# A change to a kernel

A Trainium2 kernel in Tile for eight cores. Each change is traced through the code before it is run; then its result is given, and at the end why.

## The inputs

From the reference program:

~~~python
kernel_name = 'mk_xattn_ffn_d1_seqx_r4_c6ec25'
~~~

The reference program's inputs, by name, type and shape, before any split over the cores:

~~~text
x: bfloat16 [16, 128, 256]
ctx_1024: bfloat16 [16, 128, 256]
L0_xattn_wqg: bfloat16 [256]
L0_xattn_bqg: bfloat16 [256]
L0_xattn_wkg: bfloat16 [256]
L0_xattn_bkg: bfloat16 [256]
L0_xattn_wvg: bfloat16 [256]
L0_xattn_bvg: bfloat16 [256]
L0_xattn_wql: bfloat16 [256]
L0_xattn_bql: bfloat16 [256]
L0_xattn_wkl: bfloat16 [256]
L0_xattn_bkl: bfloat16 [256]
L0_xattn_wvl: bfloat16 [256]
L0_xattn_bvl: bfloat16 [256]
L0_xattn_wp: bfloat16 [256]
L0_xattn_bp: bfloat16 [256]
L0_ffn_gate_w: bfloat16 [256, 8]
L0_ffn_w1: bfloat16 [8, 256, 1024]
L0_ffn_b1: bfloat16 [8, 1024]
L0_ffn_w2: bfloat16 [8, 1024, 256]
L0_ffn_b2: bfloat16 [8, 256]
~~~

## The kernel

This version passes the check below.

~~~python
import concourse.bass as bass
import concourse.tile as tile
from concourse import mybir
from concourse.libnrt import PhysicalAddress, get_dma_mask_from_physical, logical_to_physical_core_id
BF = mybir.dt.bfloat16
F16 = mybir.dt.float16
F32 = mybir.dt.float32
I32 = mybir.dt.int32
ALU = mybir.AluOpType
ACTF = mybir.ActivationFunctionType
AX = mybir.AxisListType
ET = mybir.EngineType
def input_shard_spec():
    ax = ("core_a", "core_b", "hbm")
    return {"x": (ax, None, None), "ctx_1024": (ax, None, None)}
def kernel(tc, ins, outs):
    nc = tc.nc
    P = 128
    x, ctx, out = ins["x"], ins["ctx_1024"], outs[0]
    L = lambda n: ins["L0_xattn_" + n]
    row = lambda ap: ap[:].unsqueeze(0)
    V, A, G, T, S = nc.vector, nc.scalar, nc.gpsimd, nc.tensor, nc.sync
    with (
        tc.sbuf_pool(name="const", bufs=1) as cp,
        tc.sbuf_pool(name="wk", bufs=1) as wp,
        tc.sbuf_pool(name="wgt", bufs=1) as wg,
        tc.sbuf_pool(name="hp", bufs=2) as hp,
        tc.psum_pool(name="pa", bufs=3) as pa,
        tc.psum_pool(name="ph", bufs=3) as ph,
        tc.psum_pool(name="po_", bufs=2) as pp,
        tc.manual_schedule(engines={ET.PE, ET.Activation, ET.DVE, ET.Pool, ET.SP}),
    ):
        def bank(shape, dt, name, pool=None):
            pool = pool or pa
            return pool.tile(shape, dt, name=name, tag="bank")
        xs = wp.tile([P, 2, 256], BF, name="xs")
        cs = wp.tile([P, 2, 256], BF, name="cs")
        wq = cp.tile([P, 2, 256], BF, name="wq")
        krow = cp.tile([P, 2, 2, 256], BF, name="krow")
        brow = cp.tile([P, 2, 256], BF, name="brow")
        vv = cp.tile([5, 256], BF, name="vv")
        wpr = cp.tile([1, 256], BF, name="wpr")
        gw = cp.tile([P, 2, 8], BF, name="gw")
        b1r = cp.tile([64, 128], BF, name="b1r")
        b2r = cp.tile([8, 256], BF, name="b2r")
        w1t = [wg.tile([P, 2, 1024], BF, name=f"w1_{e}") for e in range(8)]
        w2t = [wg.tile([P, 8, 256], BF, name=f"w2_{e}") for e in range(8)]
        def load_w(i):
            e, j = i // 4, i % 4
            if j < 2:
                S.dma_start(out=w1t[e][:, j, :], in_=ins["L0_ffn_w1"][e, j * 128:(j + 1) * 128, :])
            else:
                k = j - 2
                S.dma_start(out=w2t[e][:, 4 * k:4 * k + 4, :], in_=ins["L0_ffn_w2"][e, k * 512:(k + 1) * 512, :].rearrange("(t p) d -> p t d", p=P))
        vrow = lambda i: vv[i:i + 1, :]
        A.preload_act_table_set("natural_log_exp_and_others")
        S.dma_start(out=xs[:], in_=x[:, :, :].rearrange("b n c -> n b c"))
        A.dma_start(out=cs[:], in_=ctx[:, :, :].rearrange("b n c -> n b c"))
        bro = lambda n: row(L(n)).to_broadcast([P, 256])
        S.dma_start(out=krow[:, 0, 0, :], in_=bro("wkg"))
        A.dma_start(out=wq[:, 0, :], in_=bro("wqg"))
        S.dma_start(out=krow[:, 0, 1, :], in_=bro("wkl"))
        A.dma_start(out=wq[:, 1, :], in_=bro("wql"))
        S.dma_start(out=gw[:], in_=ins["L0_ffn_gate_w"][:, :].rearrange("(k p) e -> p k e", p=P))
        S.dma_start(out=wpr[:], in_=row(L("wp")))
        for i, n in ((1, "wvg"), (3, "bvg"), (0, "bp")):
            S.dma_start(out=vrow(i), in_=row(L(n)))
        ident = cp.tile([P, P], BF, name="ident")
        V.memset(ident[:], 0.0)
        G.affine_select(out=ident[:], in_=ident[:], compare_op=ALU.not_equal, fill=1.0, base=0, pattern=[[-1, P]], channel_multiplier=1)
        for i, n in ((0, "bqg"), (1, "bql")):
            G.dma_start(out=brow[:, i, :], in_=bro(n))
        for i, n in ((0, "bkg"), (1, "bkl")):
            G.dma_start(out=krow[:, 1, i, :], in_=bro(n))
        for i, n in ((2, "wvl"), (4, "bvl")):
            G.dma_start(out=vrow(i), in_=row(L(n)))
        for i in range(3):
            load_w(i)
        S.dma_start(out=b1r[:], in_=ins["L0_ffn_b1"][:, :].rearrange("e (t f) -> (e t) f", f=128))
        load_w(3)
        load_w(4)
        S.dma_start(out=b2r[:], in_=ins["L0_ffn_b2"][:, :])
        for i in range(5, 32):
            load_w(i)
        tri = cp.tile([P, P], BF, name="tri")
        ones = cp.tile([P, P], BF, name="ones")
        tie = cp.tile([1, 2, 8], BF, name="tie")
        epsc = cp.tile([P, 1], F32, name="epsc")
        aTb = [wp.tile([P, 4, P], BF, name=f"aTb{b}") for b in range(2)]
        V.memset(ones[:], 1.0)
        V.memset(epsc[:], 1e-5)
        ci = wp.tile([1, 12], I32, name="ci")
        for i, c in enumerate((1, 2, 256)):
            V.memset(ci[0:1, 8 + i:9 + i], c)
        co = wp.tile([1, 8], I32, name="co")
        pre = [wp.tile([P, 2, 12], BF, name=f"pre{i}") for i in range(3)]
        for t in pre:
            V.memset(t[:], 0.0)
        gz = cp.tile([P, 2, 2, 2, 8], BF, name="gz")
        V.memset(gz[:], 0.0)
        for b in range(2):
            V.memset(aTb[b][:], 0.0)
        i64 = cp.tile([P, 64], BF, name="i64")
        ctp = bank([P, 2, 2, 128], BF, "ctp")
        xtp = bank([P, 2, 2, 128], BF, "xtp")
        warm = [bank([P, 4, 128], F32, "warm0")]
        def keep_warm(n):
            for _ in range(n):
                T.matmul(warm[-1][:, 0, :], lhsT=ones[:], rhs=ones[:], start=True, stop=True)
        st = wp.tile([P, 2, 6], F32, name="st")
        mv = wp.tile([P, 2, 2], F32, name="mv")
        rs = wp.tile([P, 2], F32, name="rs")
        q0 = wp.tile([P, 2, 256], BF, name="q0")
        qq = wp.tile([P, 2, 2, 256], BF, name="qq")
        kk = [wp.tile([P, 2, 256], BF, name=f"kk{b}") for b in range(2)]
        gmean = cp.tile([P, 8], F32, name="gmean")
        gwc = cp.tile([P, 2, 8], F32, name="gwc")
        wp2 = cp.tile([P, 2], F32, name="wp2")
        xT = wp.tile([P, 2, 2, 128], BF, name="xT")
        cT = wp.tile([P, 2, 2, 128], BF, name="cT")
        colp = bank([P, 12], F32, "colp", ph)
        for b in range(2):
            V.bn_stats(out=st[:, b, :], in_=xs[:, b, :])
            V.bn_aggr(out=mv[:, b, :], in_=st[:, b, :])
            A.activation(out=rs[:, b:b + 1], in_=mv[:, b, 1:2], func=ACTF.Ln, bias=epsc[:], scale=1.0)
            A.activation(out=rs[:, b:b + 1], in_=rs[:, b:b + 1], func=ACTF.Exp, scale=-0.5)
        def mk_kk(eng, b, g):
            eng.tensor_tensor(out=kk[b][:, g, :], in0=cs[:, b, :], in1=krow[:, 0, g, :], op=ALU.mult)
        def mk_q0(b):
            V.tensor_scalar(out=q0[:, b, :], in0=xs[:, b, :], scalar1=mv[:, b, 0:1], scalar2=rs[:, b:b + 1], op0=ALU.subtract, op1=ALU.mult)
        def mk_qq(b, g):
            V.tensor_tensor(out=qq[:, b, g, :], in0=q0[:, b, :], in1=wq[:, g, :], op=ALU.mult)
        mk_kk(G, 1, 0)
        mk_kk(V, 0, 0)
        mk_q0(0)
        mk_kk(V, 0, 1)
        mk_qq(0, 0)
        mk_qq(0, 1)
        mk_q0(1)
        mk_kk(V, 1, 1)
        mk_qq(1, 0)
        mk_qq(1, 1)
        for h in range(2):
            for b in range(2):
                T.transpose(ctp[:, h, b, :], cs[:, b, h * 128:(h + 1) * 128], ident[:])
        for h in range(2):
            for b in range(2):
                T.transpose(xtp[:, h, b, :], xs[:, b, h * 128:(h + 1) * 128], ident[:])
        A.copy(out=cT[:], in_=ctp[:])
        A.copy(out=xT[:], in_=xtp[:])
        scs = [bank([P, 4, 64], F32, f"sc{b}", ph) for b in range(2)]
        begun = {}
        def sc_mm(b, bq, bk, gs=(0, 1), stop=False):
            for g in gs:
                for p in range(2):
                    for u in range(2):
                        c = p * 128 + u * 64
                        lt = brow[:, g, c:c + 64] if bq else qq[:, b, g, c:c + 64]
                        rt = krow[:, 1, g, c:c + 64] if bk else kk[b][:, g, c:c + 64]
                        T.matmul(scs[b][u * 64:(u + 1) * 64, g * 2 + p, :], lhsT=lt, rhs=rt, start=(b, u) not in begun, stop=(stop and g == 1 and p == 1), skip_group_check=True)
                        begun[b, u] = True
        for b in range(2):
            sc_mm(b, True, True)
        sc_mm(0, True, False)
        for g in range(2):
            sc_mm(0, False, True, (g,))
            sc_mm(0, False, False, (g,), stop=True)
        sc_mm(1, True, False)
        for h in range(2):
            T.matmul(colp[:, 8 + h:9 + h], lhsT=wpr[0:1, h * 128:(h + 1) * 128], rhs=ones[0:1, 0:1], start=True, stop=True)
        for k in range(2):
            T.matmul(colp[:, 0:8], lhsT=ones[:], rhs=gw[:, k, :], start=(k == 0), stop=(k == 1))
        for g in range(2):
            sc_mm(1, False, True, (g,))
            sc_mm(1, False, False, (g,), stop=True)
        colb = bank([P, 2, 6], BF, "colb", pp)
        for h in range(2):
            T.transpose(colb[:, h, 0:5], vv[:, h * 128:(h + 1) * 128], ident[0:5, 0:5])
        mxs = [wp.tile([P, 2, 4], F32, name=f"mx{b}") for b in range(2)]
        def row_max(b):
            V.tensor_reduce(out=mxs[b][:, 0, :], in_=scs[b][:], axis=AX.X, op=ALU.max)
        def neg_max(b):
            V.tensor_scalar(out=mxs[b][:, 1, :], in0=mxs[b][:, 0, :], scalar1=-1.0 / 16.0, scalar2=None, op0=ALU.mult)
        row_max(0)
        V.tensor_scalar(out=gmean[:], in0=colp[:, 0:8], scalar1=1.0 / 256.0, scalar2=None, op0=ALU.mult)
        neg_max(0)
        A.activation(out=wp2[:], in_=colp[:, 8:10], func=ACTF.Copy, scale=2.0)
        V.tensor_tensor(out=gwc[:], in0=gw[:], in1=gmean[:].unsqueeze(1).to_broadcast([P, 2, 8]), op=ALU.subtract)
        G.tensor_tensor(out=i64[:], in0=ident[:, 0:64], in1=ident[:, 64:128], op=ALU.add)
        tiei = cp.tile([1, 2, 8], F32, name="tiei")
        G.iota(tiei[:], pattern=[[0, 2], [1, 8]], base=0, channel_multiplier=0, allow_small_or_imprecise_dtypes=True)
        G.tensor_scalar(out=tie[:], in0=tiei[:], scalar1=-1e-30, scalar2=None, op0=ALU.mult)
        gh = cp.tile([P, 2, 2, 8], BF, name="gh")
        gwp = cp.tile([P, 2, 8], F32, name="gwp")
        gph = cp.tile([P, 2, 2, 8], BF, name="gph")
        G.tensor_copy(out=gh[:, 0, :, :], in_=gwc[:])
        G.tensor_tensor(out=gh[:, 1, :, :], in0=gwc[:], in1=gh[:, 0, :, :], op=ALU.subtract)
        G.tensor_tensor(out=gwp[:], in0=gwc[:], in1=wp2[:].unsqueeze(2).to_broadcast([P, 2, 8]), op=ALU.mult)
        G.tensor_copy(out=gph[:, 0, :, :], in_=gwp[:])
        G.tensor_tensor(out=gph[:, 1, :, :], in0=gwp[:], in1=gph[:, 0, :, :], op=ALU.subtract)
        for u in range(2):
            G.tensor_copy(out=gz[u * 64:(u + 1) * 64, u, :, :, :], in_=gph[u * 64:(u + 1) * 64, :, :, :])
        w64 = cp.tile([P, 2, 64], BF, name="w64")
        for p in range(2):
            A.activation(out=w64[:, p, :], in_=i64[:], func=ACTF.Copy, scale=wp2[:, p:p + 1])
        vT = {(g, h): wp.tile([P, 2, 128], BF, name=f"vT{g}{h}") for g in range(2) for h in range(2)}
        exs = [wp.tile([P, 4, 64], F32, name=f"ex{b}") for b in range(2)]
        sms = [wp.tile([P, 4], F32, name=f"sm{b}") for b in range(2)]
        ats = [wp.tile([P, 4, 64], BF, name=f"at{b}") for b in range(2)]
        rcs = [wp.tile([P, 4], F32, name=f"r{b}") for b in range(2)]
        dif = wp.tile([P, 4, 64], F32, name="dif")
        vcol = cp.tile([P, 2, 6], F32, name="vcol")
        bpc = cp.tile([P, 2], BF, name="bpc")
        def recip(b, js):
            V.reciprocal(out=rcs[b][:, js], in_=sms[b][:, js])
        def norm_a(b, js):
            V.tensor_tensor(out=ats[b][:, js, :], in0=exs[b][:, js, :], in1=rcs[b][:, js].unsqueeze(2).to_broadcast([P, 2, 64]), op=ALU.mult)
        ja, jb = slice(0, 2), slice(2, 4)
        def mk_vT(eng, g, h):
            eng.tensor_scalar(out=vT[g, h][:], in0=cT[:, h, :, :], scalar1=vcol[:, h, 1 + g:2 + g], scalar2=vcol[:, h, 3 + g:4 + g], op0=ALU.mult, op1=ALU.add)
        row_max(1)
        V.tensor_copy(out=vcol[:, :, 0:5], in_=colb[:, :, 0:5])
        V.tensor_tensor(out=dif[:], in0=scs[1][:], in1=mxs[1][:, 0, :].unsqueeze(2).to_broadcast([P, 4, 64]), op=ALU.subtract)
        for j in range(4):
            A.activation(out=exs[0][:, j, :], in_=scs[0][:, j, :], func=ACTF.Exp, scale=1.0 / 16.0, bias=mxs[0][:, 1, j:j + 1], accum_out=sms[0][:, j:j + 1])
        A.activation(out=exs[1][:], in_=dif[:], func=ACTF.Exp, scale=1.0 / 16.0)
        V.tensor_copy(out=bpc[:], in_=colb[:, :, 0])
        recip(0, ja)
        mk_vT(V, 0, 0)
        norm_a(0, ja)
        recip(0, jb)
        mk_vT(V, 1, 0)
        norm_a(0, jb)
        V.tensor_reduce(out=sms[1][:], in_=exs[1][:], axis=AX.X, op=ALU.add)
        recip(1, slice(0, 4))
        norm_a(1, ja)
        norm_a(1, jb)
        mk_vT(G, 0, 1)
        A.activation(out=vT[1, 1][:], in_=cT[:, 1, :, :], func=ACTF.Identity, scale=vcol[:, 1, 2:3], bias=vcol[:, 1, 4:5])
        iotap1 = cp.tile([P, 512], F16, name="iotap1")
        G.affine_select(out=tri[:], in_=ones[:], compare_op=ALU.is_ge, fill=0.0, base=0, pattern=[[1, P]], channel_multiplier=-1)
        G.iota(iotap1[:], pattern=[[1, 512]], base=1, channel_multiplier=0, allow_small_or_imprecise_dtypes=True)
        yT = wp.tile([P, 2, 768], BF, name="yT")
        yl = [wp.tile([P, 2, 256], BF, name=f"yl{i}") for i in range(2)]
        for t in yl:
            G.memset(t[:], 0.0)
        zps = bank([P, 2, 8], F32, "zps", ph)
        T.matmul(zps[:], lhsT=ones[0:1, :], rhs=tie[:], start=True, stop=False, skip_group_check=True)
        for b in range(2):
            for p in range(2):
                for l in range(2):
                    T.matmul(zps[:, b, :], lhsT=xT[:, p, b, :], rhs=gh[:, l, p, :], start=False, stop=False, skip_group_check=True)
                    T.matmul(zps[:, b, :], lhsT=bpc[:, p:p + 1].to_broadcast([P, P]), rhs=gh[:, l, p, :], start=False, stop=False, skip_group_check=True)
        pos = []
        def po_pre(b):
            po = bank([P, 256], F32, f"po{b}", pp)
            T.matmul(po[:], lhsT=ident[:], rhs=xs[:, b, :], start=True, stop=False, skip_group_check=True)
            T.matmul(po[:], lhsT=ones[0:1, :], rhs=vv[0:1, :], start=False, stop=False, skip_group_check=True)
            pos.append(po)
        po_pre(0)
        po_pre(1)
        wps, whi = [None] * 2, [None] * 2
        atps = [[None] * 2 for _ in range(2)]
        def w_mm(b):
            wps[b] = bank([P, 4, 2, 8], F32, f"wps{b}")
            for j in range(4):
                for u in range(2):
                    T.matmul(wps[b][u * 64:(u + 1) * 64, j, :, :], lhsT=ats[b][:, j, :], rhs=gz[:, u, :, j % 2, :], start=(j == 0), stop=(j == 3), skip_group_check=True)
        def tr_mm(b):
            atps[b] = [bank([P, 4, 64], F32, f"atp{b}{u}") for u in range(2)]
            for j in range(4):
                for u in range(2):
                    sl = slice(u * 64, (u + 1) * 64)
                    T.matmul(atps[b][u][sl, j, :], lhsT=ats[b][sl, j, :], rhs=w64[sl, j % 2, :], start=True, stop=True)
        def a_ev(b):
            if b == 0:
                A.copy(out=aTb[b][0:64, :, 0:64], in_=atps[b][0][0:64, :, :])
            else:
                V.tensor_copy(out=aTb[b][0:64, :, 0:64], in_=atps[b][0][0:64, :, :])
            A.copy(out=aTb[b][64:128, :, 64:128], in_=atps[b][1][64:128, :, :])
        def w_ev(b):
            whi[b] = wp.tile([P, 4, 8], BF, name=f"whi{b}")
            with nc.allow_low_precision(reason="sum of two fp32, rounded once"):
                V.tensor_reduce(out=whi[b][:], in_=wps[b][:].rearrange("p j l e -> p j e l"), axis=AX.X, op=ALU.add)
        def z_mm(b):
            for j in range(4):
                g, p = j // 2, j % 2
                T.matmul(zps[:, b, :], lhsT=vT[g, p][:, b, :], rhs=whi[b][:, j, :], start=False, stop=(j == 3), skip_group_check=True)
        def po_mm(b):
            for p in range(2):
                for g in range(2):
                    T.matmul(pos[b][:, p * 128:(p + 1) * 128], lhsT=vT[g, p][:, b, :], rhs=aTb[b][:, g * 2 + p, :], start=False, stop=(p == 1 and g == 1), skip_group_check=True)
        m8 = wp.tile([P, 2, 8], F32, name="m8")
        msk = wp.tile([P, 2, 8], BF, name="msk")
        st2 = wp.tile([P, 2, 6], F32, name="st2")
        mv2 = wp.tile([P, 2, 2], F32, name="mv2")
        rs2 = wp.tile([P, 2], F32, name="rs2")
        nmr = wp.tile([P, 2], F32, name="nmr")
        xn = wp.tile([P, 2, 256], BF, name="xn")
        tr_mm(0)
        w_mm(0)
        a_ev(0)
        w_ev(0)
        tr_mm(1)
        w_mm(1)
        po_mm(0)
        a_ev(1)
        w_ev(1)
        z_mm(0)
        V.bn_stats(out=st2[:, 0, :], in_=pos[0][:])
        po_mm(1)
        z_mm(1)
        V.max(out=m8[:, 0, :], in_=zps[:, 0, :])
        V.bn_aggr(out=mv2[:, 0, :], in_=st2[:, 0, :])
        A.activation(out=rs2[:, 0:1], in_=mv2[:, 0, 1:2], func=ACTF.Ln, bias=epsc[:], scale=1.0)
        A.activation(out=rs2[:, 0:1], in_=rs2[:, 0:1], func=ACTF.Exp, scale=-0.5)
        b1p = bank([P, 64], BF, "b1p", ph)
        T.transpose(b1p[:], b1r[:], ident[0:64, 0:64])
        cum = bank([P, 3, 8], F32, "cum")
        warm.append(bank([P, 4, 128], F32, "warm1"))
        V.bn_stats(out=st2[:, 1, :], in_=pos[1][:])
        V.max(out=m8[:, 1, :], in_=zps[:, 1, :])
        V.bn_aggr(out=mv2[:, 1, :], in_=st2[:, 1, :])
        for b in range(2):
            V.tensor_scalar(out=msk[:, b, :], in0=zps[:, b, :], scalar1=m8[:, b, 1:2], scalar2=None, op0=ALU.is_ge)
        V.scalar_tensor_tensor(out=nmr[:, 0:1], in0=mv2[:, 0, 0:1], scalar=-1.0, in1=rs2[:, 0:1], op0=ALU.mult, op1=ALU.mult)
        keep_warm(4)
        T.matmul(cum[:, 0, :], lhsT=tri[:], rhs=msk[:, 0, :], start=True, stop=False, skip_group_check=True)
        T.matmul(cum[:, 1, :], lhsT=ones[:], rhs=msk[:, 0, :], start=False, stop=False, skip_group_check=True)
        T.matmul(cum[:, 2, :], lhsT=ones[:], rhs=msk[:, 0, :], start=False, stop=False, skip_group_check=True)
        T.matmul(cum[:, 1, :], lhsT=tri[:], rhs=msk[:, 1, :], start=False, stop=False, skip_group_check=True)
        T.matmul(cum[:, 2, :], lhsT=ones[:], rhs=msk[:, 1, :], start=False, stop=True, skip_group_check=True)
        A.activation(out=rs2[:, 1:2], in_=mv2[:, 1, 1:2], func=ACTF.Ln, bias=epsc[:], scale=1.0)
        A.activation(out=rs2[:, 1:2], in_=rs2[:, 1:2], func=ACTF.Exp, scale=-0.5)
        A.activation(out=xn[:, 0, :], in_=pos[0][:], func=ACTF.Identity, scale=rs2[:, 0:1], bias=nmr[:, 0:1])
        b1c = cp.tile([P, 64], F32, name="b1c")
        A.copy(out=b1c[:], in_=b1p[:])
        A.preload_act_table(ACTF.Gelu)
        V.tensor_scalar(out=ci[0:1, 0:8], in0=cum[0:1, 2, :], scalar1=1.0, scalar2=None, op0=ALU.max)
        pos1 = wp.tile([P, 2, 8], F32, name="pos1")
        V.tensor_tensor(out=pos1[:], in0=cum[:, 0:2, :], in1=msk[:], op=ALU.mult)
        prs, xcs = {}, {}
        def mk_pr(e):
            prs[e] = hp.tile([P, 2, 256], BF, name="pr", bufs=5)
            for b in range(2):
                V.tensor_scalar(out=prs[e][:, b, :], in0=iotap1[:, 0:256], scalar1=pos1[:, b, e:e + 1], scalar2=None, op0=ALU.is_equal)
        mk_pr(0)
        V.tensor_scalar(out=xn[:, 1, :], in0=pos[1][:], scalar1=mv2[:, 1, 0:1], scalar2=rs2[:, 1:2], op0=ALU.subtract, op1=ALU.mult)
        t1 = wp.tile([P, 2, 8], F32, name="t1")
        for i in range(3):
            src = msk[:] if i == 0 else pre[i - 1][:, :, 4:12]
            sh = 1 << i
            if i == 0:
                G.tensor_copy(out=pre[2][:, :, 4:12], in_=msk[:])
                G.tensor_tensor(out=pre[0][:, :, 5:12], in0=msk[:, :, 0:7], in1=pre[2][:, :, 3:10], op=ALU.add)
            elif i == 1:
                G.tensor_tensor(out=pre[1][:, :, 4:12], in0=pre[0][:, :, 4:12], in1=pre[0][:, :, 2:10], op=ALU.add)
            else:
                G.tensor_tensor(out=pre[2][:, :, 4:12], in0=pre[1][:, :, 4:12], in1=pre[1][:, :, 0:8], op=ALU.add)
        V.tensor_tensor(out=t1[:], in0=zps[:], in1=m8[:, :, 0:1].to_broadcast([P, 2, 8]), op=ALU.is_ge)
        SR = {}
        for key, eng, et in (("pe", T, ET.PE), ("dve", V, ET.DVE), ("act", A, ET.Activation)):
            _, v = nc.values_load_multi_w_load_instructions(ci[0:1, 0:11], engines=[et], min_val=1, max_val=256,
                                                            skip_runtime_bounds_check_because="counts of 256 tokens, each expert at most once per token")
            r1, r2, r256 = v[8:11]
            un = (r1, r1)
            shp = [[(r1, v[i]), un, un, un] for i in range(8)]
            if key == "dve":
                shp = [[(r1, v[i]), (r256, r2), un, un] for i in range(8)]
            regs = [eng.shape_register(i) for i in range(len(shp))]
            SR[key] = (regs, shp)
        def set_regs(key, eng, groups):
            regs, shp = SR[key]
            for i in groups:
                eng.move_shape(regs[4 * i:4 * i + 4], shp[4 * i:4 * i + 4])
        set_regs("pe", T, (0,))
        set_regs("dve", V, (0, 1))
        set_regs("act", A, (0, 1))
        pe, ac, dv = (SR[k][0] for k in ("pe", "act", "dve"))
        dz = wp.tile([P, 2], F32, name="dz")
        G.tensor_tensor(out=dz[:], in0=m8[:, :, 0], in1=m8[:, :, 1], op=ALU.subtract)
        G.tensor_tensor(out=dz[:], in0=dz[:], in1=rs2[:], op=ALU.mult)
        th = wp.tile([P, 2], F32, name="th")
        A.activation(out=th[:], in_=dz[:], func=ACTF.Tanh, scale=0.5)
        wch = wp.tile([P, 2, 2], F32, name="wch")
        for c in range(2):
            G.tensor_scalar(out=wch[:, :, c], in0=th[:], scalar1=0.5 - c, scalar2=0.5, op0=ALU.mult, op1=ALU.add)
        oh = wp.tile([P, 2, 2, 8], F32, name="oh")
        G.tensor_copy(out=oh[:, :, 0, :], in_=t1[:])
        G.tensor_tensor(out=oh[:, :, 1, :], in0=msk[:], in1=t1[:], op=ALU.subtract)
        gp = bank([P, 3, 8], F32, "gp")
        gs = wp.tile([P, 2, 2], F32, name="gs")
        ogs = wp.tile([P, 2, 2, 8], F32, name="ogs")
        pwb = [wp.tile([P, 512], BF, name=f"pwb{b}") for b in range(2)]
        pwa = [[wp.tile([P, 512], BF, name=f"pwa{b}{c}") for c in range(2)] for b in range(2)]
        comb = wp.tile([P, 2, 8], BF, name="comb")
        ow = wp.tile([P, 2, 2, 8], F32, name="ow")
        offs = []
        def gp_mm():
            for b in range(2):
                T.matmul(gp[:, b, :], lhsT=tri[:], rhs=msk[:, b, :], start=(b == 0), stop=False, skip_group_check=True)
            T.matmul(gp[:, 1, :], lhsT=ones[:], rhs=msk[:, 0, :], start=False, stop=False, skip_group_check=True)
            for j in range(3):
                for b in range(2):
                    T.matmul(gp[:, j, :], lhsT=ones[:], rhs=pre[2][:, b, 4:12], start=False, stop=(j == 2 and b == 1), skip_group_check=True)
        def mk_off():
            V.tensor_scalar(out=co[:], in0=gp[0:1, 2, :], scalar1=512.0, scalar2=None, op0=ALU.min)
            V.tensor_tensor(out=ogs[:], in0=oh[:], in1=gp[:, 0:2, :].unsqueeze(2).to_broadcast([P, 2, 2, 8]), op=ALU.mult)
            for et in (ET.Pool, ET.DVE):
                _, v = nc.values_load_multi_w_load_instructions(co[0:1, :], engines=[et], min_val=0, max_val=512,
                                                                skip_runtime_bounds_check_because="clamped to 512")
                offs.append(v)
            V.tensor_reduce(out=gs[:], in_=ogs[:], axis=AX.X, op=ALU.add)
        def mk_pwa(b, c):
            (V, G)[c].tensor_scalar(out=pwa[b][c][:], in0=iotap1[:], scalar1=gs[:, b, c:c + 1], scalar2=wch[:, b, c:c + 1], op0=ALU.is_equal, op1=ALU.mult)
        def mk_pwb(b):
            V.tensor_tensor(out=pwb[b][:], in0=pwa[b][0][:], in1=pwa[b][1][:], op=ALU.add)
        def mk_comb():
            G.tensor_tensor(out=ow[:], in0=oh[:], in1=wch[:].unsqueeze(3).to_broadcast([P, 2, 2, 8]), op=ALU.mult)
            G.tensor_tensor(out=comb[:], in0=ow[:, :, 0, :], in1=ow[:, :, 1, :], op=ALU.add)
        hTs, pws, ys = {}, {}, {}
        def disp(e):
            xcp = bank([P, 2, 256], F32, "xcp")
            for k in range(2):
                for b in range(2):
                    T.matmul(xcp[:, k, :].shape_from_register(pe[e]), lhsT=xn[:, b, k * 128:(k + 1) * 128], rhs=prs[e][:, b, :].shape_from_register(pe[e]), start=(b == 0), stop=(b == 1))
            xcs[e] = hp.tile([P, 2, 256], BF, name="xc", bufs=3)
            if e == 1:
                mk_pr(2)
            V.tensor_copy(out=xcs[e][:].shape_from_register(dv[e]), in_=xcp[:].shape_from_register(dv[e]))
        def fc1(e, pairs):
            if e not in hTs:
                hTs[e] = hp.tile([P, 8, 256], BF, name="hT")
            for f2 in pairs:
                hb = bank([P, 2, 256], F32, "hb", ph)
                for i in range(2):
                    f = 2 * f2 + i
                    for k in range(2):
                        T.matmul(hb[:, i, :].shape_from_register(pe[e]), lhsT=w1t[e][:, k, f * 128:(f + 1) * 128],
                                 rhs=xcs[e][:, k, :].shape_from_register(pe[e]), start=(k == 0), stop=(k == 1))
                for i in range(2):
                    f = 2 * f2 + i
                    A.activation(out=hTs[e][:, f, :].shape_from_register(ac[e]), in_=hb[:, i, :].shape_from_register(ac[e]), func=ACTF.Gelu,
                                 bias=b1c[:, e * 8 + f:e * 8 + f + 1])
        def fc2(e):
            yb = bank([P, 2, 256], F32, "yb")
            for f in range(8):
                for k in range(2):
                    T.matmul(yb[:, k, :].shape_from_register(pe[e]), lhsT=w2t[e][:, f, k * 128:(k + 1) * 128],
                             rhs=hTs[e][:, f, :].shape_from_register(pe[e]), start=(f == 0 and k == 0), stop=(f == 7), skip_group_check=True)
            V.tensor_copy(out=yl[e % 2][:].shape_from_register(dv[e]), in_=yb[:].shape_from_register(dv[e]))
            eng = G if e < 7 else V
            eng.tensor_copy(out=yT[:, :, bass.ds(offs[eng is V][e], 256)], in_=yl[e % 2][:])
        def ptp(q):
            pt = bank([P, 256], BF, "ptp")
            for b in range(2):
                T.transpose(pt[:, b * 128:(b + 1) * 128], pwb[b][:, q * 128:(q + 1) * 128], ident[:])
            pws[q] = wp.tile([P, 256], BF, name=f"pw{q}")
            V.tensor_copy(out=pws[q][:], in_=pt[:])
        def trans(q):
            yp = bank([P, 256], BF, "yp")
            for k in range(2):
                T.transpose(yp[:, k * 128:(k + 1) * 128], yT[:, k, q * 128:(q + 1) * 128], ident[:])
            ys[q] = wp.tile([P, 256], BF, name=f"y{q}")
            if q % 2 == 0:
                V.tensor_copy(out=ys[q][:], in_=yp[:])
            else:
                A.copy(out=ys[q][:], in_=yp[:])
        def comb_mm(q):
            for b in range(2):
                T.matmul(pos[b][:], lhsT=pws[q][:, b * 128:(b + 1) * 128], rhs=ys[q][:], start=False, stop=(q == 3), skip_group_check=True)
        disp(0)
        mk_pr(1)
        set_regs("pe", T, (1,))
        fc1(0, (0, 1, 2))
        gp_mm()
        mk_off()
        disp(1)
        fc1(0, (3,))
        for e in range(8):
            if e < 7:
                fc1(e + 1, (0, 1, 2))
            if e + 2 < 8:
                disp(e + 2)
            if e < 2:
                for b in range(2):
                    mk_pwa(b, 1 - e)
            if e == 2:
                mk_comb()
                for b in range(2):
                    mk_pwb(b)
            if e < 7:
                fc2(e)
                fc1(e + 1, (3,))
            else:
                trans(0)
                trans(1)
                for b in range(2):
                    T.matmul(pos[b][:], lhsT=cTs[:, b, :], rhs=b2r[:], start=False, stop=False, skip_group_check=True)
                comb_mm(0)
                comb_mm(1)
                fc2(e)
            if e == 0:
                mk_pr(3)
            if 2 < e < 7:
                ptp(e - 3)
            if e == 5:
                cbT = bank([8, 2, 128], BF, "cbT")
                for b in range(2):
                    T.transpose(cbT[:, b, :], comb[:, b, :], ident[:])
                cTs = wp.tile([8, 2, 128], BF, name="cTs")
                V.tensor_copy(out=cTs[:], in_=cbT[:])
            if e + 4 < 8:
                mk_pr(e + 4)
        trans(2)
        trans(3)
        comb_mm(2)
        comb_mm(3)
        mine = wp.tile([P, 2, 256], BF, name="mine")
        groups = ((1, 2), (3, 4), (5, 6), (7,))
        slot = {r: (g, i) for g, rs_ in enumerate(groups) for i, r in enumerate(rs_)}
        every = [wp.tile([P, len(rs_), 512], BF, name=f"every{g}") for g, rs_ in enumerate(groups)]
        V.tensor_copy(out=mine[:, 0, :], in_=pos[0][:])
        A.copy(out=mine[:, 1, :], in_=pos[1][:])
        with tc.collective(replica_groups=[list(range(8))], shared_outs=[t[:] for t in every], sems=len(groups)) as cc:
            for arm in tc.SwitchCoreId([ET.Pool, ET.SP, ET.Activation], n=128):
                r = arm.logical % 8
                phys = [logical_to_physical_core_id(arm.logical - r + i, arm.node_id_4, trn_type="TRN2") for i in range(8)]
                if r == 0:
                    cc.wait_entry_barrier(synchronizes=[t[:] for t in every])
                    for g, rs_ in enumerate(groups):
                        cc.wait_inc(cc.sems[g], sum(bin(get_dma_mask_from_physical(phys[i], phys[0])).count("1") for i in rs_), acquire=[every[g][:]])
                    S.dma_start(out=out[0:2, :, :].rearrange("b n c -> n b c"), in_=mine[:])
                    for g, rs_ in enumerate(groups):
                        (S, A)[g % 2].dma_start(out=out[2 * rs_[0]:2 * rs_[-1] + 2, :, :].rearrange("q n c -> n q c"),
                                                in_=every[g][:].rearrange("p r (b c) -> p (r b) c", b=2))
                else:
                    pa = PhysicalAddress.from_phys(phys[0], node_id=arm.node_id_4)
                    g, i = slot[r]
                    cc.remote_dma(every[g][:, i, :], mine[:].rearrange("p b c -> p (b c)"), remote_sem=cc.sems[g], pid=pa.pnc, routing_id=pa.rid,
                                  dma_engine_mask=get_dma_mask_from_physical(phys[r], phys[0]))
~~~

## The check

Each version is built for the chip and then run in the instruction-level simulator with its race detector on. The run must end, and the outputs must be finite and agree with the reference within bounds. A version can fail by a data race, a semaphore race, a deadlock, NaN or inf, wrong values, a read of memory that it has not written, or a refusal by the build. The simulator fills memory that was never written with NaN and refuses most reads of bytes that still belong to an earlier tile. Tile gives a tile its slot at its first write; tiles of one tag take their slots in the order in which the code first writes them, while other ready work may be reordered; a deadlock over slots is found when the kernel is built.

## Change 1, to the kernel above

~~~diff
--- before.py
+++ after.py
@@ -159,17 +159,20 @@
                         rt = krow[:, 1, g, c:c + 64] if bk else kk[b][:, g, c:c + 64]
                         T.matmul(scs[b][u * 64:(u + 1) * 64, g * 2 + p, :], lhsT=lt, rhs=rt, start=(b, u) not in begun, stop=(stop and g == 1 and p == 1), skip_group_check=True)
                         begun[b, u] = True
-        for b in range(2):
-            sc_mm(b, True, True)
+        a, c = (0,), (1,)
         sc_mm(0, True, False)
-        for g in range(2):
-            sc_mm(0, False, True, (g,))
-            sc_mm(0, False, False, (g,), stop=True)
-        sc_mm(1, True, False)
+        sc_mm(0, True, True, a)
+        sc_mm(0, False, False, a)
+        sc_mm(0, False, True, a)
+        sc_mm(0, False, False, c)
+        sc_mm(0, True, True, c)
+        sc_mm(0, False, True, c, stop=True)
+        sc_mm(1, True, True)
         for h in range(2):
             T.matmul(colp[:, 8 + h:9 + h], lhsT=wpr[0:1, h * 128:(h + 1) * 128], rhs=ones[0:1, 0:1], start=True, stop=True)
         for k in range(2):
             T.matmul(colp[:, 0:8], lhsT=ones[:], rhs=gw[:, k, :], start=(k == 0), stop=(k == 1))
+        sc_mm(1, True, False)
         for g in range(2):
             sc_mm(1, False, True, (g,))
             sc_mm(1, False, False, (g,), stop=True)
@@ -184,7 +187,7 @@
         row_max(0)
         V.tensor_scalar(out=gmean[:], in0=colp[:, 0:8], scalar1=1.0 / 256.0, scalar2=None, op0=ALU.mult)
         neg_max(0)
-        A.activation(out=wp2[:], in_=colp[:, 8:10], func=ACTF.Copy, scale=2.0)
+        V.tensor_scalar(out=wp2[:], in0=colp[:, 8:10], scalar1=2.0, scalar2=None, op0=ALU.mult)
         V.tensor_tensor(out=gwc[:], in0=gw[:], in1=gmean[:].unsqueeze(1).to_broadcast([P, 2, 8]), op=ALU.subtract)
         G.tensor_tensor(out=i64[:], in0=ident[:, 0:64], in1=ident[:, 64:128], op=ALU.add)
         tiei = cp.tile([1, 2, 8], F32, name="tiei")
@@ -202,7 +205,7 @@
             G.tensor_copy(out=gz[u * 64:(u + 1) * 64, u, :, :, :], in_=gph[u * 64:(u + 1) * 64, :, :, :])
         w64 = cp.tile([P, 2, 64], BF, name="w64")
         for p in range(2):
-            A.activation(out=w64[:, p, :], in_=i64[:], func=ACTF.Copy, scale=wp2[:, p:p + 1])
+            G.tensor_scalar(out=w64[:, p, :], in0=i64[:], scalar1=wp2[:, p:p + 1], scalar2=None, op0=ALU.mult)
         vT = {(g, h): wp.tile([P, 2, 128], BF, name=f"vT{g}{h}") for g in range(2) for h in range(2)}
         exs = [wp.tile([P, 4, 64], F32, name=f"ex{b}") for b in range(2)]
         sms = [wp.tile([P, 4], F32, name=f"sm{b}") for b in range(2)]
@@ -218,25 +221,25 @@
         ja, jb = slice(0, 2), slice(2, 4)
         def mk_vT(eng, g, h):
             eng.tensor_scalar(out=vT[g, h][:], in0=cT[:, h, :, :], scalar1=vcol[:, h, 1 + g:2 + g], scalar2=vcol[:, h, 3 + g:4 + g], op0=ALU.mult, op1=ALU.add)
+        for j in range(4):
+            A.activation(out=exs[0][:, j, :], in_=scs[0][:, j, :], func=ACTF.Exp, scale=1.0 / 16.0, bias=mxs[0][:, 1, j:j + 1], accum_out=sms[0][:, j:j + 1])
         row_max(1)
         V.tensor_copy(out=vcol[:, :, 0:5], in_=colb[:, :, 0:5])
+        recip(0, ja)
         V.tensor_tensor(out=dif[:], in0=scs[1][:], in1=mxs[1][:, 0, :].unsqueeze(2).to_broadcast([P, 4, 64]), op=ALU.subtract)
-        for j in range(4):
-            A.activation(out=exs[0][:, j, :], in_=scs[0][:, j, :], func=ACTF.Exp, scale=1.0 / 16.0, bias=mxs[0][:, 1, j:j + 1], accum_out=sms[0][:, j:j + 1])
         A.activation(out=exs[1][:], in_=dif[:], func=ACTF.Exp, scale=1.0 / 16.0)
-        V.tensor_copy(out=bpc[:], in_=colb[:, :, 0])
-        recip(0, ja)
-        mk_vT(V, 0, 0)
         norm_a(0, ja)
         recip(0, jb)
-        mk_vT(V, 1, 0)
+        V.tensor_copy(out=bpc[:], in_=colb[:, :, 0])
         norm_a(0, jb)
         V.tensor_reduce(out=sms[1][:], in_=exs[1][:], axis=AX.X, op=ALU.add)
         recip(1, slice(0, 4))
         norm_a(1, ja)
         norm_a(1, jb)
         mk_vT(G, 0, 1)
-        A.activation(out=vT[1, 1][:], in_=cT[:, 1, :, :], func=ACTF.Identity, scale=vcol[:, 1, 2:3], bias=vcol[:, 1, 4:5])
+        mk_vT(G, 1, 0)
+        for g, h in ((1, 1), (0, 0)):
+            A.activation(out=vT[g, h][:], in_=cT[:, h, :, :], func=ACTF.Identity, scale=vcol[:, h, 1 + g:2 + g], bias=vcol[:, h, 3 + g:4 + g])
         iotap1 = cp.tile([P, 512], F16, name="iotap1")
         G.affine_select(out=tri[:], in_=ones[:], compare_op=ALU.is_ge, fill=0.0, base=0, pattern=[[1, P]], channel_multiplier=-1)
         G.iota(iotap1[:], pattern=[[1, 512]], base=1, channel_multiplier=0, allow_small_or_imprecise_dtypes=True)
@@ -245,12 +248,13 @@
         for t in yl:
             G.memset(t[:], 0.0)
         zps = bank([P, 2, 8], F32, "zps", ph)
-        T.matmul(zps[:], lhsT=ones[0:1, :], rhs=tie[:], start=True, stop=False, skip_group_check=True)
-        for b in range(2):
-            for p in range(2):
-                for l in range(2):
-                    T.matmul(zps[:, b, :], lhsT=xT[:, p, b, :], rhs=gh[:, l, p, :], start=False, stop=False, skip_group_check=True)
-                    T.matmul(zps[:, b, :], lhsT=bpc[:, p:p + 1].to_broadcast([P, P]), rhs=gh[:, l, p, :], start=False, stop=False, skip_group_check=True)
+        def z_pre():
+            T.matmul(zps[:], lhsT=ones[0:1, :], rhs=tie[:], start=True, stop=False, skip_group_check=True)
+            for b in range(2):
+                for p in range(2):
+                    for l in range(2):
+                        T.matmul(zps[:, b, :], lhsT=xT[:, p, b, :], rhs=gh[:, l, p, :], start=False, stop=False, skip_group_check=True)
+                        T.matmul(zps[:, b, :], lhsT=bpc[:, p:p + 1].to_broadcast([P, P]), rhs=gh[:, l, p, :], start=False, stop=False, skip_group_check=True)
         pos = []
         def po_pre(b):
             po = bank([P, 256], F32, f"po{b}", pp)
@@ -299,6 +303,7 @@
         xn = wp.tile([P, 2, 256], BF, name="xn")
         tr_mm(0)
         w_mm(0)
+        z_pre()
         a_ev(0)
         w_ev(0)
         tr_mm(1)
@@ -306,23 +311,30 @@
         po_mm(0)
         a_ev(1)
         w_ev(1)
+        A.preload_act_table(ACTF.Gelu)
+        po_mm(1)
         z_mm(0)
-        V.bn_stats(out=st2[:, 0, :], in_=pos[0][:])
-        po_mm(1)
         z_mm(1)
-        V.max(out=m8[:, 0, :], in_=zps[:, 0, :])
-        V.bn_aggr(out=mv2[:, 0, :], in_=st2[:, 0, :])
-        A.activation(out=rs2[:, 0:1], in_=mv2[:, 0, 1:2], func=ACTF.Ln, bias=epsc[:], scale=1.0)
-        A.activation(out=rs2[:, 0:1], in_=rs2[:, 0:1], func=ACTF.Exp, scale=-0.5)
         b1p = bank([P, 64], BF, "b1p", ph)
         T.transpose(b1p[:], b1r[:], ident[0:64, 0:64])
         cum = bank([P, 3, 8], F32, "cum")
         warm.append(bank([P, 4, 128], F32, "warm1"))
+        eps2 = cp.tile([P, 2], F32, name="eps2")
+        nhalf = cp.tile([P, 1], F32, name="nhalf")
+        G.memset(nhalf[:], -0.5)
+        def ln2(b):
+            G.tensor_scalar(out=eps2[:, b:b + 1], in0=mv2[:, b, 1:2], scalar1=1e-5, scalar2=None, op0=ALU.add)
+            G.tensor_tensor(out=rs2[:, b:b + 1], in0=eps2[:, b:b + 1], in1=nhalf[:], op=ALU.pow)
+        V.bn_stats(out=st2[:, 0, :], in_=pos[0][:])
+        V.max(out=m8[:, 0, :], in_=zps[:, 0, :])
+        V.bn_aggr(out=mv2[:, 0, :], in_=st2[:, 0, :])
+        ln2(0)
+        V.max(out=m8[:, 1, :], in_=zps[:, 1, :])
         V.bn_stats(out=st2[:, 1, :], in_=pos[1][:])
-        V.max(out=m8[:, 1, :], in_=zps[:, 1, :])
+        V.tensor_scalar(out=msk[:, 0, :], in0=zps[:, 0, :], scalar1=m8[:, 0, 1:2], scalar2=None, op0=ALU.is_ge)
         V.bn_aggr(out=mv2[:, 1, :], in_=st2[:, 1, :])
-        for b in range(2):
-            V.tensor_scalar(out=msk[:, b, :], in0=zps[:, b, :], scalar1=m8[:, b, 1:2], scalar2=None, op0=ALU.is_ge)
+        ln2(1)
+        V.tensor_scalar(out=msk[:, 1, :], in0=zps[:, 1, :], scalar1=m8[:, 1, 1:2], scalar2=None, op0=ALU.is_ge)
         V.scalar_tensor_tensor(out=nmr[:, 0:1], in0=mv2[:, 0, 0:1], scalar=-1.0, in1=rs2[:, 0:1], op0=ALU.mult, op1=ALU.mult)
         keep_warm(4)
         T.matmul(cum[:, 0, :], lhsT=tri[:], rhs=msk[:, 0, :], start=True, stop=False, skip_group_check=True)
@@ -330,22 +342,20 @@
         T.matmul(cum[:, 2, :], lhsT=ones[:], rhs=msk[:, 0, :], start=False, stop=False, skip_group_check=True)
         T.matmul(cum[:, 1, :], lhsT=tri[:], rhs=msk[:, 1, :], start=False, stop=False, skip_group_check=True)
         T.matmul(cum[:, 2, :], lhsT=ones[:], rhs=msk[:, 1, :], start=False, stop=True, skip_group_check=True)
-        A.activation(out=rs2[:, 1:2], in_=mv2[:, 1, 1:2], func=ACTF.Ln, bias=epsc[:], scale=1.0)
-        A.activation(out=rs2[:, 1:2], in_=rs2[:, 1:2], func=ACTF.Exp, scale=-0.5)
         A.activation(out=xn[:, 0, :], in_=pos[0][:], func=ACTF.Identity, scale=rs2[:, 0:1], bias=nmr[:, 0:1])
         b1c = cp.tile([P, 64], F32, name="b1c")
         A.copy(out=b1c[:], in_=b1p[:])
-        A.preload_act_table(ACTF.Gelu)
         V.tensor_scalar(out=ci[0:1, 0:8], in0=cum[0:1, 2, :], scalar1=1.0, scalar2=None, op0=ALU.max)
         pos1 = wp.tile([P, 2, 8], F32, name="pos1")
         V.tensor_tensor(out=pos1[:], in0=cum[:, 0:2, :], in1=msk[:], op=ALU.mult)
+        V.scalar_tensor_tensor(out=nmr[:, 1:2], in0=mv2[:, 1, 0:1], scalar=-1.0, in1=rs2[:, 1:2], op0=ALU.mult, op1=ALU.mult)
+        A.activation(out=xn[:, 1, :], in_=pos[1][:], func=ACTF.Identity, scale=rs2[:, 1:2], bias=nmr[:, 1:2])
         prs, xcs = {}, {}
         def mk_pr(e):
             prs[e] = hp.tile([P, 2, 256], BF, name="pr", bufs=5)
             for b in range(2):
                 V.tensor_scalar(out=prs[e][:, b, :], in0=iotap1[:, 0:256], scalar1=pos1[:, b, e:e + 1], scalar2=None, op0=ALU.is_equal)
         mk_pr(0)
-        V.tensor_scalar(out=xn[:, 1, :], in0=pos[1][:], scalar1=mv2[:, 1, 0:1], scalar2=rs2[:, 1:2], op0=ALU.subtract, op1=ALU.mult)
         t1 = wp.tile([P, 2, 8], F32, name="t1")
         for i in range(3):
             src = msk[:] if i == 0 else pre[i - 1][:, :, 4:12]
@@ -449,8 +459,16 @@
                     T.matmul(yb[:, k, :].shape_from_register(pe[e]), lhsT=w2t[e][:, f, k * 128:(k + 1) * 128],
                              rhs=hTs[e][:, f, :].shape_from_register(pe[e]), start=(f == 0 and k == 0), stop=(f == 7), skip_group_check=True)
             V.tensor_copy(out=yl[e % 2][:].shape_from_register(dv[e]), in_=yb[:].shape_from_register(dv[e]))
+            if e == 7:
+                trans(0)
+                trans(1)
             eng = G if e < 7 else V
             eng.tensor_copy(out=yT[:, :, bass.ds(offs[eng is V][e], 256)], in_=yl[e % 2][:])
+            if e == 7:
+                for b in range(2):
+                    T.matmul(pos[b][:], lhsT=cTs[:, b, :], rhs=b2r[:], start=False, stop=False, skip_group_check=True)
+                comb_mm(0)
+                comb_mm(1)
         def ptp(q):
             pt = bank([P, 256], BF, "ptp")
             for b in range(2):
@@ -462,7 +480,7 @@
             for k in range(2):
                 T.transpose(yp[:, k * 128:(k + 1) * 128], yT[:, k, q * 128:(q + 1) * 128], ident[:])
             ys[q] = wp.tile([P, 256], BF, name=f"y{q}")
-            if q % 2 == 0:
+            if q == 2:
                 V.tensor_copy(out=ys[q][:], in_=yp[:])
             else:
                 A.copy(out=ys[q][:], in_=yp[:])
@@ -493,12 +511,6 @@
                 fc2(e)
                 fc1(e + 1, (3,))
             else:
-                trans(0)
-                trans(1)
-                for b in range(2):
-                    T.matmul(pos[b][:], lhsT=cTs[:, b, :], rhs=b2r[:], start=False, stop=False, skip_group_check=True)
-                comb_mm(0)
-                comb_mm(1)
                 fc2(e)
             if e == 0:
                 mk_pr(3)
~~~

### Trace

1. The hunks, in order.
 - Scores: the `sc_mm` calls into `scs[0]`, `scs[1]` (pool `ph`) are reordered, and `a`, `c` are new names.
 - `wp2` moves from A to V (PSUM `colp` to SBUF). `w64` moves from A to G.
 - The softmax block is reordered on V and A. `bpc` is written later, `vT[1,0]` goes to G, `vT[0,0]` to A.
 - The `zps` seeding becomes `z_pre()`, called after `w_mm(0)`.
 - The Gelu preload moves up, and `po_mm(1)` precedes `z_mm(0)`. The second layer norm uses `eps2`, `nhalf` and a Pool `pow` in place of Ln/Exp.
 - `xn[:, 1, :]` moves from V to A through `nmr[:, 1:2]`.
 - For expert 7, `trans(0)`, `trans(1)`, the `b2r` matmul and two `comb_mm` move inside `fc2`. `ys[0]` moves to A.

2. Are all four bias/product terms still summed once per head group? For b=0, `sc_mm(0, True, False)` covers both g. Group `a` then gets (T,T), (F,F), (F,T), and group `c` gets (F,F), (T,T), (F,T). That is four terms each. For b=1, (T,T) and (T,F) cover both g, and the g loop adds (F,T) and (F,F). The count matches the old one: 4 terms × 2 g × 2 p × 2 u = 32 matmuls per b.

3. Does `start` still fall once per bank and quadrant pair? The first (0,0) matmul writes partitions 0:64, column block 0, with `start=(b, u) not in begun`; the first (0,1) writes 64:128. Each clears the bits of its own two quadrants across the bank. Blocks 1..3 then meet clear bits and overwrite, and later terms add, which is the rule the Trainium skill's PSUM page states. No second start reaches the bank, and the last `sc_mm(0, False, True, c, stop=True)` carries stop at g=1, p=1. Sound.

4. Operands of the reordered scores: (T,F) reads `brow` and `kk[0]`, and `qq[:, 0]` is read from the first (F,F). All are written in earlier lines. The names `a`, `c` shadow nothing live: `sc_mm` has its own local `c`, and later loops rebind `c` before use.

5. `ph` slots: first writes run sc0, sc1, colp, then zps, b1p, hb. Three slots exist, so zps needs one release. sc0 is released by `row_max(0)` and the four Exp, sc1 by `row_max(1)` and `dif`, colp by `gmean` and the new V `wp2`. Do any of these wait on PE work behind `z_pre`? The Exp need `neg_max(0)`, `dif` needs `row_max(1)`, and these need only scores already issued on PE. No cycle.

6. `pp` slots: colb, po0, po1 with two buffers. po1 waits for colb's last reader, now the later `V.tensor_copy(out=bpc[:], ...)`. V before it runs `row_max(1)`, vcol, `recip(0, ja)`, `dif`, `norm_a(0, ja)`, `recip(0, jb)`. Those need scores and A's Exp on `scs[0]`, nothing from `po_pre(1)` or later. The line `po_pre(1)` therefore gets its slot.

7. `pa` slots: ctp and xtp are emptied by A copies; atp00, atp01, wps0 fill three slots; `z_pre` uses none of them. PE then holds at `tr_mm(1)` until `a_ev(0)` and `w_ev(0)`, whose inputs were issued before `z_pre`. What does `z_pre` itself wait for? `tie` and `gh` from G, `xT` from A, `bpc` from V; all precede and none depends on `a_ev`.

8. `w64` on G: `G.tensor_scalar(out=w64[:, p, :], in0=i64[:], scalar1=wp2[:, p:p + 1], ...)` has SBUF operands only, and `wp2` was written by V from PSUM, as V may. `wp2` precedes `gwp` and `w64`. `mk_vT(G, 1, 0)` reads `cT` and `vcol`, both SBUF. The A loop for (1,1) and (0,0) uses scale `vcol[:, h, 1+g]` and bias `vcol[:, h, 3+g]`, the indices of `mk_vT`. All four keys (0,1), (1,0), (1,1), (0,0) are written once, before `po_mm` and `z_mm`.

9. Softmax order: `recip(0, ja)` reads `sms[0][:, 0:2]`, written by the Exp loop now above it in the code. `recip(0, jb)` reads columns 2:4 from the same loop. `norm_a(0, jb)` follows `recip(0, jb)`. For b=1, the chain `dif`, `exs[1]`, `sms[1]`, recip, norm keeps its order.

10. Table: after `A.preload_act_table(ACTF.Gelu)`, does A still call Ln or Exp? The four removed lines were the only later ones. Identity, Copy, Tanh and Gelu remain; the Tanh already followed the preload before, and the Trainium skill's ScalarE page says cheap functions sit in every set.

11. Layer norm: `G.memset(nhalf[:], -0.5)` precedes `ln2`. For b=0, `eps2[:, 0:1]` = var + 1e-5 and `rs2[:, 0:1]` = that to the power -0.5, positive input, so finite. b=1 is alike in column 1. `bn_aggr` for each b stands before its `ln2`. All operands are fp32 in SBUF, one [P,1] shape. Is `pow` legal in a Pool tensor_tensor? The Trainium skill does not say; no printed line refuses it, so a residual doubt remains.

12. `nmr[:, 1:2]` = -mean·rs2, then Identity gives pos·rs2 - mean·rs2, the former value. V waits there for G's `ln2(1)`, which waits for V's earlier `bn_aggr`. G has no wait on later V work, since the `pre` adds come after and need `msk`, written before `nmr`.

13. `z_mm(0)` and `z_mm(1)` both precede `V.max`. `whi[0]`, `whi[1]` are evacuated earlier, and `po_mm(1)` needs `aTb[1]` from `a_ev(1)`, also earlier. Statistics of `pos[0]` now follow `po_mm(0)` and `po_mm(1)` on PE; the banks differ and the tiles are tracked.

14. Expert 7. The closures `trans`, `comb_mm`, `cTs` are defined before the call at e=7 (`cTs` at e=5). Could `trans(0)` or `trans(1)` need expert 7's rows? Rows total 512 and a count is at most 256, so offs[7] = 512 - count7 ≥ 256. They read 0:256 and are still coded before V's yT write. The rows below offs[7] come from experts 0..6. `trans(2)`, `trans(3)` come after.

15. `pa` at the end: yb, yp0, yp1, then yp2, yp3. V empties yb before its yT copy, and A empties yp0 and yp1 behind the expert 7 Gelus, which need no yp. V's yT copy waits for the two transposes, which wait for slots freed by earlier V copies (yb6, pt3) and for yT writes on G. No ring forms. `ys[0]`, `ys[1]` are written by A before `comb_mm`; `pws[0..3]` were made at e=3..6.

16. Weighing: slots, accumulation bits, operand memories and write-before-read all hold. Rounding changes are small (score order, ScalarE in place of V for `vT[0,0]`, direct power for rstd), though top-2 choices could be sensitive. The riskiest new access is the Pool `pow` into `rs2`, whose input is kept positive by the `scalar1=1e-5` add; the later `bpc` read of colb closes with V's independence from `po_pre(1)`. The forecast is a pass.

Verdict before the run: it passes the check (chance of passing: 86 in 100).

### Result

The version passed the check.

## Why change 1 passed

A near version read memory that it had not written, or went out of bounds:

~~~text
concourse.bass_interp.WorkerFailure: Worker process crashed during simulation: 1 (exit code 1), 2 (exit code 1), 3 (exit code 1), 4 (exit code 1), 5 (exit code 1), 6 (exit code 1), 7 (exit code 1), 8 (exit code 1)
Worker 1 raised RuntimeError: Attempt to read data for sbuf tensor sm0_371 (id: 71) accessed memory that's uninitialized
(The other workers' errors are in this exception's `raised`, and on stderr.)
~~~

From that version to this one:

~~~diff
--- before.py
+++ after.py
@@ -222,10 +222,10 @@
         def mk_vT(eng, g, h):
             eng.tensor_scalar(out=vT[g, h][:], in0=cT[:, h, :, :], scalar1=vcol[:, h, 1 + g:2 + g], scalar2=vcol[:, h, 3 + g:4 + g], op0=ALU.mult, op1=ALU.add)
+        for j in range(4):
+            A.activation(out=exs[0][:, j, :], in_=scs[0][:, j, :], func=ACTF.Exp, scale=1.0 / 16.0, bias=mxs[0][:, 1, j:j + 1], accum_out=sms[0][:, j:j + 1])
         row_max(1)
         V.tensor_copy(out=vcol[:, :, 0:5], in_=colb[:, :, 0:5])
         recip(0, ja)
         V.tensor_tensor(out=dif[:], in0=scs[1][:], in1=mxs[1][:, 0, :].unsqueeze(2).to_broadcast([P, 4, 64]), op=ALU.subtract)
-        for j in range(4):
-            A.activation(out=exs[0][:, j, :], in_=scs[0][:, j, :], func=ACTF.Exp, scale=1.0 / 16.0, bias=mxs[0][:, 1, j:j + 1], accum_out=sms[0][:, j:j + 1])
         A.activation(out=exs[1][:], in_=dif[:], func=ACTF.Exp, scale=1.0 / 16.0)
         norm_a(0, ja)
@@ -346,9 +346,9 @@
         b1c = cp.tile([P, 64], F32, name="b1c")
         A.copy(out=b1c[:], in_=b1p[:])
-        A.activation(out=xn[:, 1, :], in_=pos[1][:], func=ACTF.Identity, scale=rs2[:, 1:2], bias=nmr[:, 1:2])
         V.tensor_scalar(out=ci[0:1, 0:8], in0=cum[0:1, 2, :], scalar1=1.0, scalar2=None, op0=ALU.max)
         pos1 = wp.tile([P, 2, 8], F32, name="pos1")
         V.tensor_tensor(out=pos1[:], in0=cum[:, 0:2, :], in1=msk[:], op=ALU.mult)
         V.scalar_tensor_tensor(out=nmr[:, 1:2], in0=mv2[:, 1, 0:1], scalar=-1.0, in1=rs2[:, 1:2], op0=ALU.mult, op1=ALU.mult)
+        A.activation(out=xn[:, 1, :], in_=pos[1][:], func=ACTF.Identity, scale=rs2[:, 1:2], bias=nmr[:, 1:2])
         prs, xcs = {}, {}
         def mk_pr(e):
~~~

The easiest place to break was the moved softmax start. `recip(0, ja)` reads `sms[0][:, 0:2]`, and its only writers are the `accum_out=sms[0][:, j:j + 1]` of the first two of the four Exp calls. In this version the `for j in range(4):` Exp loop stands above `row_max(1)` and `recip(0, ja)`, so the read has an earlier write to wait for.

In the near version the loop stood after `dif`, below `recip(0, ja)`. The reciprocal then had no earlier writer, and the message is a read of "sbuf tensor sm0_371" that is "uninitialized". The message names the tile, not the reader; the code gives `recip(0, ja)`, the only `sms[0]` read above the loop, since the other, `recip(0, jb)`, stands below it.

The rule, seen in the code and the message: a dependency runs from a write to a read only if the write stands earlier in the code. V and A are separate queues, and nothing else puts the write before the read.

The same rule covers `nmr[:, 1:2]`. The near version placed the A Identity into `xn[:, 1, :]` above the `V.scalar_tensor_tensor` that fills that column; here the write comes first. That second fault is not run: the simulator stopped at `sm0_371`.

Before change 1, `recip(0, ja)` followed the Exp loop, and `xn[:, 1, :]` did not use `nmr`.

The trace in hindsight. The forecast was right. Step 9 decided it, with "written by the Exp loop now above it in the code", the very order the near version lacked.

Step 6 is false in "Those need scores and A's Exp on `scs[0]`": the `vcol` copy in its list also reads `colb`, from transposes issued before `po_pre(0)`, so its conclusion stands.

Step 7 is false in "PE then holds at `tr_mm(1)` until `a_ev(0)` and `w_ev(0)`": `tr_mm(1)` opens two tiles and so needs two of the three slots, and the third is needed only by `w_mm(1)`. Its conclusion stands, since the inputs of both evacuations were issued before `z_pre`.

Step 12 derives the value of `xn[:, 1, :]` but does not quote the order of the `nmr` write and the Identity, which the near version had reversed.

Step 11 left open whether the Pool `pow` is accepted; the pass settles that for the build and simulator, not for the chip. Step 16's doubt about top-2 sensitivity to rounding is settled within the check's bounds.

To carry over. When a change moves a read on one engine relative to its writer on another, check for each tile column read, accumulator outputs included, that a write stands earlier in the code.
